# A change to a kernel

A Trainium2 kernel in Tile for eight cores. Each change is traced through the code before it is run; then its result is given, and at the end why.

## The inputs

From the reference program:

~~~python
kernel_name = 'mk_early_fusion_d1_tok_img1024_r4_a06761'
~~~

The reference program's inputs, by name, type and shape, before any split over the cores:

~~~text
x: bfloat16 [16, 3, 96, 96]
txt: bfloat16 [16, 77, 256]
L0_tok_ln1_g: bfloat16 [768]
L0_tok_ln1_b: bfloat16 [768]
L0_tok_W_proj: bfloat16 [768, 256]
L0_tok_b_proj: bfloat16 [256]
L0_tok_ln2_g: bfloat16 [256]
L0_tok_ln2_b: bfloat16 [256]
L0_tok_cls_token: bfloat16 [1, 1, 256]
L0_tok_pos_emb: bfloat16 [1, 37, 256]
L0_attn_w_attn: bfloat16 [768, 256]
L0_attn_w_proj: bfloat16 [256, 256]
L0_ffn_gate_w: bfloat16 [256, 8]
L0_ffn_w1: bfloat16 [8, 256, 1024]
L0_ffn_b1: bfloat16 [8, 1024]
L0_ffn_w2: bfloat16 [8, 1024, 256]
L0_ffn_b2: bfloat16 [8, 256]
~~~

## The kernel

This version passes the check below.

~~~python
import numpy as np
import ml_dtypes
import concourse.bass as bass
from concourse import mybir
from concourse.replica_groups import get_cc_xor_peer_info
BF = mybir.dt.bfloat16
F32 = mybir.dt.float32
F16 = mybir.dt.float16
U32 = mybir.dt.uint32
I32 = mybir.dt.int32
AF = mybir.ActivationFunctionType
ALU = mybir.AluOpType
AX = mybir.AxisListType
RANKS = ("core_a", "core_b", "hbm")
T = 114
CAP = 64
ZR = 101
NEG = -1.0e30
GROUP = [list(range(8))]
def input_shard_spec():
    return {
        "x": (RANKS, None, None, None),
        "txt": (RANKS, None, None),
    }
def _consts():
    n = np.arange(128)
    ident = np.eye(128, dtype=np.float32)
    mask = np.where(n[None, :] > n[:, None], NEG, 0.0).astype(np.float32)
    tri = (n[:, None] < n[None, :]).astype(np.float32)
    hm = (n[:, None] // 16 == np.arange(8)[None, :]).astype(np.float32)
    base = np.tile(float(CAP) * np.arange(8, dtype=np.float32), (128, 1))
    return np.concatenate([-ident, mask, tri, hm, base], 1)
def _slots():
    q, e, p = np.meshgrid(np.arange(4), np.arange(8), np.arange(16), indexing="ij")
    return (e * CAP + q * 16 + p).reshape(-1).astype(np.float16)[None].repeat(128, 0)
def kernel(tc, ins, outs):
    nc = tc.nc
    E = mybir.EngineType
    with tc.manual_schedule(engines={E.PE, E.DVE, E.Activation, E.SP}):
        _kernel(tc, nc, ins, outs)
def _kernel(tc, nc, ins, outs):
    V, S, P, PE = nc.vector, nc.scalar, nc.gpsimd, nc.tensor
    E = mybir.EngineType
    out = outs[0]
    g = {k[3:] if k.startswith("L0_") else k: v for k, v in ins.items()}
    cmat = _consts()
    cdram = nc.inline_tensor(cmat.astype(ml_dtypes.bfloat16), "cmat")
    e8_dram = nc.inline_tensor(np.arange(8, dtype=np.uint32)[None].repeat(128, 0), "e8c")
    io_dram = nc.inline_tensor(_slots(), "slotc")
    with tc.sbuf_pool(name="sb", bufs=1) as sb, tc.psum_pool(name="ps", bufs=7) as ps, tc.psum_pool(name="pd", bufs=1) as pd:
        def bank(shape, dt=F32):
            return ps.tile(shape, dt, name="bank", tag="bank")
        def row(ap):
            return ap.rearrange("(a d) -> a d", a=1)
        zero = sb.tile([128, 512], BF, name="zero")
        V.memset(zero[:], 0.0)
        ones = sb.tile([128, 128], BF, name="ones")
        V.memset(ones[:], 1.0)
        dummy = pd.tile([128, 512], F32, name="dummy")
        def warm(n, dep=None):
            for _ in range(n):
                rhs = zero[:] if dep is None else dep
                PE.matmul(dummy[0:128, 0 : rhs.free_size()], lhsT=zero[0 : rhs.partition_size(), 0:128], rhs=rhs, start=True, stop=True)
        x36 = sb.tile([36, 16, 6, 16], BF, name="x36")
        xw = sb.tile([36, 6, 16, 16], BF, name="xw")
        wt = sb.tile([128, 2, 3, 256], BF, name="wt")
        gb = sb.tile([128, 2, 2, 3], BF, name="gb")
        ident = sb.tile([128, 128], BF, name="ident")
        P.memset(ident[:], 1.0)
        P.affine_select(out=ident[:], in_=ident[:], pattern=[[1, 128]], compare_op=ALU.is_equal, fill=0.0, base=0, channel_multiplier=-1)
        epsT = sb.tile([128, 1], F32, name="epsT")
        P.memset(epsT[:], 1e-5)
        xc = sb.tile([128, 2, 3, 2, 64], BF, name="xc")
        xsq = sb.tile([128, 2, 3, 2, 64], BF, name="xsq")
        P.memset(xc[:], 0.0)
        P.memset(xsq[:], 0.0)
        wg = sb.tile([128, 2, 3, 256], F16, name="wg")
        hb = sb.tile([T, 2, 256], BF, name="hb")
        pb = sb.tile([T, 256], BF, name="pb")
        P.memset(pb[:], 0.0)
        cst = sb.tile([128, cmat.shape[1]], BF, name="cst")
        bpr = sb.tile([1, 256], BF, name="bpr")
        g2 = sb.tile([ZR, 256], BF, name="g2")
        wa = sb.tile([128, 6, 256], BF, name="wa")
        wp = sb.tile([128, 2, 256], BF, name="wp")
        gw = sb.tile([128, 2, 8], BF, name="gw")
        iota = sb.tile([T, 512], F16, name="iota")
        e8 = sb.tile([T, 8], U32, name="e8")
        b1n = sb.tile([8, 128], BF, name="b1n")
        b2r = sb.tile([1, 256], BF, name="b2r")
        w1 = sb.tile([128, 2, 1024], BF, name="w1")
        w2 = sb.tile([128, 8, 256], BF, name="w2")
        e01 = sb.tile([1, 2], BF, name="e01")
        P.memset(e01[:, 0:1], 0.0)
        P.memset(e01[:, 1:2], 1.0)
        S.preload_act_table_set("natural_log_exp_and_others")
        nc.sync.dma_start(out=x36[:].rearrange("p i w j -> p (i w j)"), in_=g["x"].rearrange("b c (h i) v -> (b c h) (i v)", i=16))
        nc.scalar.dma_start(out=gb[:, 0], in_=g["tok_ln1_g"].rearrange("(a p c) -> p a c", a=2, c=3))
        nc.sync.dma_start(out=wt[:].rearrange("p a c e -> p a (c e)"), in_=g["tok_W_proj"].rearrange("(a p c) e -> p a (c e)", a=2, c=3))
        nc.sync.dma_start(out=gb[:, 1], in_=g["tok_ln1_b"].rearrange("(a p c) -> p a c", a=2, c=3))
        nc.sync.dma_start(out=bpr[:], in_=row(g["tok_b_proj"]))
        nc.sync.dma_start(out=wa[:], in_=g["attn_w_attn"].rearrange("(j p) c -> p j c", p=128))
        nc.sync.dma_start(out=hb[37:T], in_=g["txt"].rearrange("b t d -> t b d"))
        nc.sync.dma_start(out=hb[0:1], in_=g["tok_cls_token"][0].unsqueeze(1).to_broadcast([1, 2, 256]))
        nc.sync.dma_start(out=hb[1:37], in_=g["tok_ln2_b"].rearrange("(a b d) -> a b d", a=1, b=1).to_broadcast([36, 2, 256]))
        nc.sync.dma_start(out=pb[0:37], in_=g["tok_pos_emb"][0])
        nc.sync.dma_start(out=g2[:], in_=row(g["tok_ln2_g"]).to_broadcast([ZR, 256]))
        nc.sync.dma_start(out=cst[:], in_=cdram[:, :])
        nc.sync.dma_start(out=wp[:], in_=g["attn_w_proj"].rearrange("(j p) c -> p j c", p=128))
        nc.sync.dma_start(out=gw[:], in_=g["ffn_gate_w"].rearrange("(k p) e -> p k e", p=128))
        nc.sync.dma_start(out=iota[:], in_=io_dram[0:T, :])
        nc.sync.dma_start(out=e8[:], in_=e8_dram[0:T, :])
        ex = bass.ds(nc.sync.partition_id(), 1)
        nc.sync.dma_start(out=b1n[:], in_=g["ffn_b1"][ex].rearrange("a (j p) -> (a j) p", p=128))
        nc.sync.dma_start(out=b2r[:], in_=g["ffn_b2"][ex])
        nc.sync.dma_start(out=w1[:], in_=g["ffn_w1"][ex].rearrange("a (k p) f -> p (a k) f", p=128))
        nc.sync.dma_start(out=w2[:], in_=g["ffn_w2"][ex].rearrange("a (k p) f -> p (a k) f", p=128))
        nident = cst[:, 0:128]
        mask = cst[:, 128:256]
        tri = cst[:, 256:384]
        hm = cst[:, 384:392]
        base = cst[:, 392:400]
        warm(7)
        xv = x36[:].rearrange("p i w j -> p w i j")
        V.tensor_copy(xw[:, 0:3], xv[:, 0:3])
        S.copy(xw[:, 3:5], xv[:, 3:5])
        P.tensor_copy(xw[:, 5:6], xv[:, 5:6])
        gf = sb.tile([128, 6], F32, name="gf")
        V.tensor_copy(gf[:], gb[:, 0].rearrange("p a c -> p (a c)"))
        xt_ps = [bank([128, 3, 2, 6, 6]) for _ in range(2)]
        for ih in range(2):
            for w in range(6):
                PE.matmul(
                    xt_ps[ih][:, :, :, :, w].rearrange("p c b h -> p b c h"),
                    lhsT=xw[:, w, ih * 8 : ih * 8 + 8, :].rearrange("p i j -> p (i j)"),
                    rhs=ident[0:36, 0:36].rearrange("p (b c h) -> p b c h", b=2, c=3),
                    start=True,
                    stop=True,
                )
        warm(2)
        def scale_w(eng, j):
            ih, c = j // 3, j % 3
            if eng is S:
                S.mul(wg[:, ih, c, :], wt[:, ih, c, :], gf[:, j : j + 1])
            else:
                V.tensor_scalar(wg[:, ih, c, :], wt[:, ih, c, :], gf[:, j : j + 1], None, op0=ALU.mult)
        def xin(t, ih):
            return t[:, ih].rearrange("p c b n -> p (c b) n")[:, :, 1:37], xt_ps[ih][:].rearrange("p c b h w -> p (c b) (h w)")
        scale_w(V, 0)
        V.tensor_copy(*xin(xc, 0))
        S.activation(*xin(xsq, 1), AF.Square)
        V.tensor_copy(*xin(xc, 1))
        S.activation(*xin(xsq, 0), AF.Square)
        for j in (1, 2, 3):
            scale_w(V, j)
        for j in (4, 5):
            scale_w(S, j)
        def tok(t, j):
            return t[:, j // 3, j % 3].rearrange("p b n -> p (b n)")[:, 0:ZR]
        su_ps = bank([ZR, 2])
        for j in range(6):
            PE.matmul(su_ps[:, 0:1], lhsT=tok(xc, j), rhs=ones[:, 0:1], start=(j == 0), stop=(j == 5))
        for j in range(6):
            PE.matmul(su_ps[:, 1:2], lhsT=tok(xsq, j), rhs=ones[:, 0:1], start=(j == 0), stop=(j == 5))
        z_ps = bank([ZR, 256])
        for j in range(6):
            PE.matmul(z_ps[:], lhsT=tok(xc, j), rhs=wg[:, j // 3, j % 3, :], start=(j == 0), stop=False)
        waT = sb.tile([128, 2, 768], BF, name="waT")
        def wa_t(half, c):
            t_ps = bank([128, 3, 128], BF)
            for jj in range(3):
                PE.transpose(t_ps[:, jj, :], wa[:, half * 3 + jj, c * 128 : c * 128 + 128], ident[:])
            return lambda: S.copy(waT[:, c, half * 384 : half * 384 + 384], t_ps[:].rearrange("p a b -> p (a b)"))
        gv_ps = bank([2, 256])
        for j in range(6):
            PE.matmul(gv_ps[:], lhsT=gb[:, :, j // 3, j % 3], rhs=wt[:, j // 3, j % 3, :], start=(j == 0), stop=False)
        PE.matmul(gv_ps[:], lhsT=e01[:], rhs=bpr[:], start=False, stop=True)
        wa_e = []
        st = sb.tile([ZR, 8], F32, name="st")
        sr = sb.tile([ZR, 2], F16, name="sr")
        var, vr0, l1, is2, nh1, s2 = (st[:, i : i + 1] for i in range(6))
        V.tensor_copy(st[:, 6:8], su_ps[:])
        V.tensor_tensor(s2, st[:, 6:7], st[:, 6:7], op=ALU.mult)
        V.tensor_scalar(sr[:, 0:1], st[:, 6:7], -1.0 / 768, None, op0=ALU.mult)
        V.scalar_tensor_tensor(vr0, s2, -1.0 / 768, st[:, 7:8], op0=ALU.mult, op1=ALU.add)
        V.tensor_scalar(var, vr0, 0.0, None, op0=ALU.max)
        S.activation(l1, var, AF.Ln, bias=epsT[0:ZR], scale=1.0 / 768)
        S.activation(sr[:, 1:2], l1, AF.Exp, scale=0.5)
        S.activation(is2, l1, AF.Exp, scale=-1.0)
        V.tensor_scalar(nh1, l1, -0.5, None, op0=ALU.mult)
        gv = sb.tile([2, 256], F16, name="gv")
        S.copy(gv[:], gv_ps[:])
        id16 = sb.tile([128, 128], F16, name="id16")
        P.tensor_copy(id16[:], ident[:])
        r_ps = bank([2, ZR], F16)
        PE.transpose(r_ps[:], sr[:], id16[0:ZR, 0:ZR])
        srT = sb.tile([2, ZR], F16, name="srT")
        V.tensor_copy(srT[:], r_ps[:])
        wa_e.append(wa_t(0, 0))
        wa_e.append(wa_t(0, 1))
        PE.matmul(z_ps[:], lhsT=srT[:], rhs=gv[:], start=False, stop=True)
        wa_e[0]()
        wa_e.append(wa_t(1, 0))
        wa_e.append(wa_t(1, 1))
        h = sb.tile([T, 2, 256], F32, name="h")
        P.tensor_tensor(h[:], hb[:], pb[:].unsqueeze(1).to_broadcast([T, 2, 256]), op=ALU.add)
        P.memset(g2[0:1], 0.0)
        P.memset(g2[64:65], 0.0)
        bs = sb.tile([ZR, 6], F32, name="bs")
        mv = sb.tile([ZR, 4], F32, name="mv")
        V.bn_stats(bs[:], z_ps[:])
        V.bn_aggr(mv[:, 0:2], bs[:])
        S.activation(mv[:, 2:3], mv[:, 1:2], AF.Ln, bias=epsT[0:ZR], scale=is2)
        S.activation(mv[:, 3:4], mv[:, 2:3], AF.Exp, scale=-0.5, bias=nh1)
        wa_e[1]()
        wa_e[2]()
        zg = sb.tile([ZR, 256], F32, name="zg")
        V.scalar_tensor_tensor(zg[:], z_ps[:], mv[:, 0:1], g2[:], op0=ALU.subtract, op1=ALU.mult)
        wpT = sb.tile([128, 2, 264], F16, name="wpT")
        wp_ps = bank([128, 2, 2, 128], BF)
        for c in range(2):
            for jj in range(2):
                PE.transpose(wp_ps[:, c, jj, :], wp[:, jj, c * 128 : c * 128 + 128], ident[:])
        cm_ps = bank([128, 8])
        for k in range(2):
            PE.matmul(cm_ps[:], lhsT=ones[:], rhs=gw[:, k, :], start=(k == 0), stop=(k == 1))
        gwc = sb.tile([128, 2, 8], F32, name="gwc")
        gwb = sb.tile([128, 2, 8], F16, name="gwb")
        for k in range(2):
            V.scalar_tensor_tensor(gwc[:, k, :], cm_ps[:], -1.0 / 256, gw[:, k, :], op0=ALU.mult, op1=ALU.add)
        xn = sb.tile([T, 2, 256], F16, name="xn")
        xnT = sb.tile([128, 2, 2, T], F16, name="xnT")
        lst = [(sb.tile([T, 6], F32, name=f"lb{b}"), sb.tile([T, 4], F32, name=f"lm{b}")) for b in range(2)]
        def add_h(b):
            V.scalar_tensor_tensor(h[0:37, b, :], zg[64 * b : 64 * b + 37, :], mv[64 * b : 64 * b + 37, 3:4], h[0:37, b, :], op0=ALU.mult, op1=ALU.add)
        def stats(b):
            V.bn_stats(lst[b][0][:], h[:, b, :])
        def aggr(b):
            V.bn_aggr(lst[b][1][:, 0:2], lst[b][0][:])
        def rstd(mm, n):
            S.activation(mm[:, 2:3], mm[:, 1:2], AF.Ln, bias=epsT[0:n], scale=1.0)
            S.activation(mm[:, 3:4], mm[:, 2:3], AF.Exp, scale=-0.5)
        hmx = sb.tile([128, 8, T], F16, name="hmx")
        P.tensor_copy(hmx[:], hm.unsqueeze(2).to_broadcast([128, 8, T]))
        id32 = sb.tile([128, 128], F32, name="id32")
        P.tensor_copy(id32[:], ident[:])
        own = [sb.tile([T, 256], BF, name=f"own{b}") for b in range(2)]
        allf = [sb.tile([T, 7, 256], BF, name=f"allf{b}") for b in range(2)]
        for b in range(2):
            P.memset(allf[b][:], 0.0)
        qT = sb.tile([128, 2, 2, T], F16, name="qT")
        kT = sb.tile([128, 2, 2, T], F16, name="kT")
        kx = sb.tile([128, 2, 2, 8, T], F16, name="kx")
        va = sb.tile([T, 2, 16, 17], F16, name="va")
        P.memset(va[:, :, :, 16:17], 1.0)
        hl = sb.tile([T, 2, 8], F32, name="hl")
        hT = sb.tile([128, 2, 2, T], F32, name="hT")
        def normed(b):
            V.tensor_scalar(xn[:, b, :], h[:, b, :], lst[b][1][:, 0:1], lst[b][1][:, 3:4], op0=ALU.subtract, op1=ALU.mult)
            t_ps = bank([128, 2, 128], F16)
            for c in range(2):
                PE.transpose(t_ps[:, c, 0:T], xn[:, b, c * 128 : c * 128 + 128], id16[0:T, 0:T])
            if b == 0:
                return lambda: V.tensor_copy(xnT[:, :, b, :], t_ps[:, :, 0:T])
            return lambda: S.copy(xnT[:, :, b, :], t_ps[:, :, 0:T])
        def h_t(b):
            t_ps = bank([128, 2, 128])
            for c in range(2):
                PE.transpose(t_ps[:, c, 0:T], h[:, b, c * 128 : c * 128 + 128], id32[0:T, 0:T])
            return lambda: S.copy(hT[:, b], t_ps[:, :, 0:T])
        def h_logits(b):
            l_ps = bank([T, 8])
            for c in range(2):
                PE.matmul(l_ps[:], lhsT=hT[:, b, c, :], rhs=gwc[:, c, :], start=(c == 0), stop=(c == 1))
            V.tensor_copy(hl[:, b, :], l_ps[:])
        def keys(b):
            k_ps = bank([128, 2, T])
            for hc in range(2):
                for c in range(2):
                    PE.matmul(k_ps[:, hc, :], lhsT=waT[:, c, 256 + hc * 128 : 384 + hc * 128], rhs=xnT[:, c, b], start=(c == 0), stop=(c == 1))
            S.copy(kT[:, b], k_ps[:])
        def queries(b):
            q_ps = bank([128, 2, T])
            for hc in range(2):
                for c in range(2):
                    PE.matmul(q_ps[:, hc, :], lhsT=waT[:, c, hc * 128 : hc * 128 + 128], rhs=xnT[:, c, b], start=(c == 0), stop=(c == 1))
            S.mul(qT[:, b], q_ps[:], 0.25)
        def values(b):
            v_ps = bank([T, 256])
            for c in range(2):
                PE.matmul(v_ps[:], lhsT=xnT[:, c, b, :], rhs=waT[:, c, 512:768], start=(c == 0), stop=(c == 1))
            S.copy(va[:, b, :, 0:16], v_ps[:].rearrange("p (h d) -> p h d", h=16))
        def mk_kx(b, hc, eng=V):
            eng.tensor_tensor(kx[:, b, hc], kT[:, b, hc].unsqueeze(1).to_broadcast([128, 8, T]), hmx[:], op=ALU.mult)
        warm(4)
        add_h(0)
        stats(0)
        aggr(0)
        add_h(1)
        rstd(lst[0][1], T)
        hT_e = h_t(0)
        warm(2)
        stats(1)
        wa_e[3]()
        xn_e = normed(0)
        aggr(1)
        rstd(lst[1][1], T)
        V.tensor_copy(gwb[:], gwc[:])
        hT_e()
        xn_e()
        warm(1)
        keys(0)
        xn_e = normed(1)
        xn_e()
        queries(0)
        hT_e = h_t(1)
        mk_kx(0, 0)
        keys(1)
        queries(1)
        mk_kx(0, 1)
        hT_e()
        mx = sb.tile([T, 2, 4, 4], BF, name="mx")
        pT = sb.tile([T, 2, 16, T], F16, name="pT")
        pM = sb.tile([T, 2, 16, T], F16, name="pM")
        on = sb.tile([T, 2, 256], F16, name="on")
        rec = sb.tile([T, 2, 16], F32, name="rec")
        oT = sb.tile([128, 2, 2, T], F16, name="oT")
        h2 = sb.tile([T, 2, 256], F32, name="h2")
        lg = sb.tile([T, 2, 8], F32, name="lg")
        o_ps = [None, None]
        jk = sb.tile([T, 4, T], BF, name="jk")
        def pass1(u):
            b, qd = u // 4, u % 4
            hc, e0 = qd // 2, (qd % 2) * 4
            s_ps = bank([T, 4, T])
            if u < 3:
                PE.matmul(s_ps[:], lhsT=ident[0:T, 0:T], rhs=mask[0:T, 0:T].unsqueeze(1).to_broadcast([T, 4, T]), start=True, stop=False)
            PE.matmul(s_ps[:], lhsT=qT[:, b, hc, :], rhs=kx[:, b, hc, e0 : e0 + 4, :], start=(u >= 3), stop=True)
            if u < 3:
                V.tensor_reduce(mx[:, b, qd, :], s_ps[:], axis=AX.X, op=ALU.max)
            else:
                for e in range(4):
                    V.tensor_tensor_reduce(jk[:, e, :], s_ps[:, e, :], mask[0:T, 0:T], scale=1.0, scalar=NEG, op0=ALU.add, op1=ALU.max, accum_out=mx[:, b, qd, e : e + 1])
        def pass2(u, parts=1, between=None):
            b, qd = u // 4, u % 4
            hc, e0, n = qd // 2, (qd % 2) * 4, 4 // parts
            for p in range(parts):
                st_ps = bank([T, n, T])
                for e in range(p * n, p * n + n):
                    PE.matmul(st_ps[:, e - p * n, :], lhsT=kx[:, b, hc, e0 + e, :], rhs=qT[:, b, hc, :], start=True, stop=False)
                    PE.matmul(st_ps[:, e - p * n, :], lhsT=mx[:, b, qd, e : e + 1].to_broadcast([T, T]), rhs=nident[0:T, 0:T], start=False, stop=True)
                sl = slice(qd * 4 + p * n, qd * 4 + p * n + n)
                S.activation(pT[:, b, sl, :], st_ps[:], AF.Exp)
                if p == 0 and between:
                    between()
                P.affine_select(out=pM[:, b, sl, :], in_=pT[:, b, sl, :], pattern=[[0, n], [1, T]], compare_op=ALU.is_ge, fill=0.0, base=0, channel_multiplier=-1)
        def pv(u):
            b, qd = u // 4, u % 4
            if qd == 0:
                o_ps[b] = bank([T, 16, 17])
            for e in range(4):
                hh = qd * 4 + e
                PE.matmul(o_ps[b][:, hh, :], lhsT=pM[:, b, hh, :], rhs=va[:, b, hh, :], start=True, stop=True)
        def norm(b):
            V.reciprocal(rec[:, b, :], o_ps[b][:, :, 16])
            V.tensor_tensor(on[:, b, :].rearrange("p (h d) -> p h d", h=16), o_ps[b][:, :, 0:16], rec[:, b, :].unsqueeze(2).to_broadcast([T, 16, 16]), op=ALU.mult)
        def o_t(b):
            t_ps = bank([128, 2, 128], F16)
            for c in range(2):
                PE.transpose(t_ps[:, c, 0:T], on[:, b, c * 128 : c * 128 + 128], id16[0:T, 0:T])
            S.copy(oT[:, b], t_ps[:, :, 0:T])
        def proj(b):
            y_ps = bank([T, 264])
            for c in range(2):
                PE.matmul(y_ps[:], lhsT=oT[:, b, c, :], rhs=wpT[:, c, :], start=(c == 0), stop=(c == 1))
            return y_ps
        pass1(0)
        mk_kx(1, 1, P)
        values(0)
        pass1(1)
        wg_ps = bank([128, 2, 8])
        for c in range(2):
            for k in range(2):
                PE.matmul(wg_ps[:, c, :], lhsT=wp[:, k, c * 128 : c * 128 + 128], rhs=gwb[:, k, :], start=(k == 0), stop=(k == 1))
        pass1(2)
        mk_kx(1, 0)
        S.copy(wpT[:, :, 0:256], wp_ps[:].rearrange("p c a b -> p c (a b)"))
        V.tensor_copy(wpT[:, :, 256:264], wg_ps[:])
        pass2(0)
        pass1(3)
        values(1)
        pass2(1)
        pass1(4)
        pass2(2)
        pass1(5)
        pv(0)
        pass2(3)
        pass1(6)
        pv(1)
        pass2(4)
        pass1(7)
        pv(2)
        pass2(5)
        pv(3)
        norm(0)
        pass2(6)
        pass2(7, 2, lambda: o_t(0))
        pv(4)
        h_logits(0)
        y0 = proj(0)
        pv(5)
        pv(6)
        bt_ps = bank([128, 8], BF)
        PE.transpose(bt_ps[:], b1n[:], ident[0:8, 0:8])
        b1 = sb.tile([128, 8], F32, name="b1")
        m8 = sb.tile([T, 2, 8], F32, name="m8")
        ix = sb.tile([T, 2, 8], U32, name="ix")
        oh = sb.tile([T, 2, 8], BF, name="oh")
        D = sb.tile([T, 2, 512], F16, name="D")
        Dr = sb.tile([T, 2, 512], F16, name="Dr")
        xn2 = sb.tile([T, 2, 256], F16, name="xn2")
        rk = sb.tile([T, 2], F32, name="rk")
        junk = sb.tile([T, 2, 8], F32, name="junk")
        pr = sb.tile([T, 2, 4], F32, name="pr")
        sm = [sb.tile([T, 4], F32, name=f"sm{b}") for b in range(2)]
        sbn = [sb.tile([T, 6], F32, name=f"sbn{b}") for b in range(2)]
        def route(b, y_ps):
            V.tensor_tensor(lg[:, b, :], y_ps[:, 256:264], hl[:, b, :], op=ALU.add)
            V.tensor_tensor(h2[:, b, :], y_ps[:, 0:256], h[:, b, :], op=ALU.add)
            V.max(m8[:, b, :], lg[:, b, :])
        def route2(b):
            V.bn_stats(sbn[b][:], h2[:, b, :])
            V.max_index(ix[:, b, :], m8[:, b, :], lg[:, b, :])
            V.bn_aggr(sm[b][:, 0:2], sbn[b][:])
            V.tensor_tensor(oh[:, b, :], e8[:], ix[:, b, 0:1].to_broadcast([T, 8]), op=ALU.is_equal)
            V.tensor_scalar(xn2[:, b, :], h2[:, b, :], sm[b][:, 0:1], None, op0=ALU.subtract)
            rstd(sm[b], T)
        def slots(b):
            c_ps = bank([T, 8])
            PE.matmul(c_ps[:], lhsT=ones[0:1, 0:T], rhs=base[0:1, :], start=True, stop=False)
            if b == 1:
                PE.matmul(c_ps[:], lhsT=ones[0:T, 0:T], rhs=oh[:, 0, :], start=False, stop=False)
            PE.matmul(c_ps[:], lhsT=tri[0:T, 0:T], rhs=oh[:, b, :], start=False, stop=True)
            V.scalar_tensor_tensor(junk[:, b, :], c_ps[:], 1.0, oh[:, b, :], op0=ALU.mult, op1=ALU.mult, accum_out=rk[:, b : b + 1])
            V.tensor_scalar(Dr[:, b, :], iota[:], rk[:, b : b + 1], sm[b][:, 3:4], op0=ALU.is_equal, op1=ALU.mult)
        def prob(b):
            V.scalar_tensor_tensor(pr[:, b, 0:1], m8[:, b, 0:1], -1.0, sm[b][:, 3:4], op0=ALU.mult, op1=ALU.mult)
            S.activation(junk[:, b, :], lg[:, b, :], AF.Exp, bias=pr[:, b, 0:1], scale=sm[b][:, 3:4], accum_out=pr[:, b, 1:2])
        xd = sb.tile([128, 8, 2, 4, 16], F16, name="xd")
        d_ps = [None, None]
        def dispatch(b):
            for c in range(2):
                if b == 0:
                    d_ps[c] = bank([128, 4, 8, 16])
                PE.matmul(d_ps[c][:], lhsT=xn2[:, b, c * 128 : c * 128 + 128], rhs=Dr[:, b, :], start=(b == 0), stop=(b == 1))
        U = sb.tile([128, 2, 4, T], F16, name="U")
        def u_t(b):
            u_ps = bank([128, 4, T], F16)
            for q in range(4):
                PE.transpose(u_ps[:, q, :], D[:, b, q * 128 : q * 128 + 128], id16[0:T, 0:T])
            return u_ps
        route(0, y0)
        pv(7)
        norm(1)
        h_logits(1)
        warm(1)
        o_t(1)
        route2(0)
        slots(0)
        P.tensor_scalar(D[:, 0, :], iota[:], rk[:, 0:1], None, op0=ALU.is_equal)
        y1 = proj(1)
        dispatch(0)
        route(1, y1)
        V.tensor_copy(b1[:], bt_ps[:])
        route2(1)
        prob(0)
        warm(2, xn2[:, 0, :])
        slots(1)
        warm(2)
        dispatch(1)
        for c in range(2):
            src = d_ps[c][:].rearrange("p q e s -> p e q s")
            if c == 0:
                V.tensor_copy(xd[:, :, c], src)
            else:
                S.copy(xd[:, :, c], src)
        prob(1)
        S.preload_act_table_set("gelu_and_others")
        ya = [bank([128, 256]) for _ in range(4)]
        for q in range(4):
            PE.matmul(ya[q][:], lhsT=ones[0:1, :], rhs=b2r[:], start=True, stop=False)
        warm(1, xd[:, :, 0])
        V.tensor_scalar(D[:, 1, :], iota[:], rk[:, 1:2], None, op0=ALU.is_equal)
        u_ps = [u_t(b) for b in range(2)]
        for b in range(2):
            V.tensor_copy(U[:, b], u_ps[b][:])
        n_ps = bank([1, 8])
        for b in range(2):
            PE.matmul(n_ps[:], lhsT=ones[0:T, 0:1], rhs=oh[:, b, :], start=(b == 0), stop=(b == 1))
        most = sb.tile([1, 1], I32, name="most")
        V.tensor_reduce(most[:], n_ps[:], axis=AX.X, op=ALU.max)
        for b in range(2):
            V.reciprocal(pr[:, b, 2:3], pr[:, b, 1:2])
        ov = out.rearrange("(r b) t d -> t b r d", b=2)
        xr = sb.tile([128, 8, 2, 64], F16, name="xr")
        yd = sb.tile([128, 4, 256], BF, name="yd")
        yr = sb.tile([128, 4, 256], BF, name="yr")
        with tc.collective(replica_groups=GROUP, shared_outs=[xr[:], yr[:], allf[0][:], allf[1][:]], sems=4) as cc:
            s1, s2, s3, s4 = cc.sems
            n1 = cc.remote_dma_broadcast_einops(
                xr[:].rearrange("p r k c -> p r (k c)"), xd[:].rearrange("p r k q c -> p r (k q c)"), remote_sem=s1, rearrange="R p S c -> S p R c"
            )
            cc.wait_inc(s1, n1, acquire=[xr[:]])
            hT2 = sb.tile([128, 8, 4, 8, 16], BF, name="hT2")
            warm(1)
            def second(f, q):
                PE.matmul(ya[q][:], lhsT=hT2[:, f, q].rearrange("a r p -> a (r p)"), rhs=w2[:, f, :], start=False, stop=(f == 7))
            for f in range(8):
                f_ps = bank([128, 8, 4, 16])
                for k in range(2):
                    PE.matmul(f_ps[:], lhsT=w1[:, k, f * 128 : f * 128 + 128], rhs=xr[:, :, k, :], start=(k == 0), stop=(k == 1))
                S.activation(hT2[:, f].rearrange("a q r p -> a r q p"), f_ps[:], AF.Gelu, bias=b1[:, f : f + 1])
                if f >= 2:
                    for q in range(4):
                        second(f - 2, q)
            for q in range(4):
                second(6, q)
                second(7, q)
                if q % 2 == 0:
                    V.tensor_copy(yd[:, q, :], ya[q][:])
                else:
                    S.copy(yd[:, q, :], ya[q][:])
            n2 = cc.remote_dma_broadcast_einops(yr[:], yd[:], remote_sem=s2, rearrange="R (S p) q c -> S (R p) q c")
            cc.wait_inc(s2, n2, acquire=[yr[:]])
            full = nc.values_load(most[0:1, 0:1], engines=[E.PE, E.DVE, E.Activation, E.SP, E.Pool], min_val=0, max_val=2 * T)
            with tc.If(full > CAP, preferred_fallthrough_block=False):
                fx = sb.tile([128, 2, 2, T], F16, name="fx")
                for b in range(2):
                    V.tensor_scalar(xn2[:, b, :], xn2[:, b, :], sm[b][:, 3:4], None, op0=ALU.mult)
                    t_ps = bank([128, 2, T], F16)
                    for c in range(2):
                        PE.transpose(t_ps[:, c, :], xn2[:, b, c * 128 : c * 128 + 128], id16[0:T, 0:T])
                    V.tensor_copy(fx[:, :, b], t_ps[:])
                fb1 = sb.tile([8, 128], BF, name="fb1")
                fb2 = sb.tile([1, 256], BF, name="fb2")
                fbt = sb.tile([128, 8], F32, name="fbt")
                fw1 = sb.tile([128, 2, 1024], BF, name="fw1")
                fw2 = sb.tile([128, 8, 256], BF, name="fw2")
                fh = sb.tile([128, 8, 2, T], BF, name="fh")
                co = sb.tile([T, 2], F32, name="co")
                ne = sb.tile([T, 1], F32, name="ne")
                ef = sb.tile([T, 2], F32, name="ef")
                V.tensor_copy(ef[:], ix[:, :, 0])
                V.memset(ne[:], 0.0)
                with tc.For_i(0, 8, 1) as e:
                    es = bass.ds(e, 1)
                    nc.sync.dma_start(out=fb1[:], in_=g["ffn_b1"][es].rearrange("a (j p) -> (a j) p", p=128))
                    nc.sync.dma_start(out=fb2[:], in_=g["ffn_b2"][es])
                    nc.sync.dma_start(out=fw1[:], in_=g["ffn_w1"][es].rearrange("a (k p) f -> p (a k) f", p=128))
                    nc.sync.dma_start(out=fw2[:], in_=g["ffn_w2"][es].rearrange("a (k p) f -> p (a k) f", p=128))
                    t_ps = bank([128, 8], BF)
                    PE.transpose(t_ps[:], fb1[:], ident[0:8, 0:8])
                    V.tensor_copy(fbt[:], t_ps[:])
                    for f in range(8):
                        f_ps = bank([128, 2, T])
                        for k in range(2):
                            PE.matmul(f_ps[:], lhsT=fw1[:, k, f * 128 : f * 128 + 128], rhs=fx[:, k], start=(k == 0), stop=(k == 1))
                        S.activation(fh[:, f], f_ps[:], AF.Gelu, bias=fbt[:, f : f + 1])
                    for b in range(2):
                        y_ps = bank([T, 256])
                        PE.matmul(y_ps[:], lhsT=ones[0:1, 0:T], rhs=fb2[:], start=True, stop=False)
                        for f in range(8):
                            PE.matmul(y_ps[:], lhsT=fh[:, f, b, :], rhs=fw2[:, f, :], start=False, stop=(f == 7))
                        V.tensor_scalar(co[:, b : b + 1], ef[:, b : b + 1], ne[:], pr[:, b, 2:3], op0=ALU.is_equal, op1=ALU.mult)
                        V.scalar_tensor_tensor(h2[:, b, :], y_ps[:], co[:, b : b + 1], h2[:, b, :], op0=ALU.mult, op1=ALU.add)
                    V.tensor_scalar(ne[:], ne[:], 1.0, None, op0=ALU.add)
                for b in range(2):
                    V.memset(pr[:, b, 2:3], 0.0)
            warm(5, hT2[:, 7])
            for b in range(2):
                c_ps = bank([T, 256])
                for q in range(4):
                    PE.matmul(c_ps[:], lhsT=U[:, b, q, :], rhs=yr[:, q, :], start=(q == 0), stop=(q == 3))
                V.scalar_tensor_tensor(own[b][:], c_ps[:], pr[:, b, 2:3], h2[:, b, :], op0=ALU.mult, op1=ALU.add)
                nc.sync.dma_start(out=ov[:, b, 0], in_=own[b][:])
            for arm in tc.SwitchCoreId([E.Pool], n=512):
                me = arm.logical % 8
                if me:
                    to = get_cc_xor_peer_info(arm.logical, me, node_id_4=arm.node_id_4)
                    for b, sem in enumerate((s3, s4)):
                        cc.remote_dma(allf[b][:, me - 1, :], own[b][:], remote_sem=sem, pid=to.peer_pid, routing_id=to.peer_routing_id, dma_engine_mask=to.peer_dma_mask)
                else:
                    masks = [get_cc_xor_peer_info(arm.logical ^ r, r, node_id_4=arm.node_id_4).peer_dma_mask for r in range(1, 8)]
                    for b, sem in enumerate((s3, s4)):
                        cc.wait_inc(sem, sum(m.bit_count() for m in masks), acquire=[allf[b][:]])
        nc.sync.dma_start(out=ov[:, 0, 1:8], in_=allf[0][:])
        nc.scalar.dma_start(out=ov[:, 1, 1:8], in_=allf[1][:])
~~~

## The check

Each version is built for the chip and then run in the instruction-level simulator with its race detector on. The run must end, and the outputs must be finite and agree with the reference within bounds. A version can fail by a data race, a semaphore race, a deadlock, NaN or inf, wrong values, a read of memory that it has not written, or a refusal by the build. The simulator fills memory that was never written with NaN and refuses most reads of bytes that still belong to an earlier tile. Tile gives a tile its slot at its first write; tiles of one tag take their slots in the order in which the code first writes them, while other ready work may be reordered; a deadlock over slots is found when the kernel is built.

## Change 1, to the kernel above

~~~diff
--- before.py
+++ after.py
@@ -13,7 +13,8 @@
 AX = mybir.AxisListType
 RANKS = ("core_a", "core_b", "hbm")
 T = 114
-CAP = 64
+SLOTS = 64
+CAP = 63
 ZR = 101
 NEG = -1.0e30
 GROUP = [list(range(8))]
@@ -28,11 +29,11 @@
     mask = np.where(n[None, :] > n[:, None], NEG, 0.0).astype(np.float32)
     tri = (n[:, None] < n[None, :]).astype(np.float32)
     hm = (n[:, None] // 16 == np.arange(8)[None, :]).astype(np.float32)
-    base = np.tile(float(CAP) * np.arange(8, dtype=np.float32), (128, 1))
+    base = np.tile(float(SLOTS) * np.arange(8, dtype=np.float32), (128, 1))
     return np.concatenate([-ident, mask, tri, hm, base], 1)
 def _slots():
     q, e, p = np.meshgrid(np.arange(4), np.arange(8), np.arange(16), indexing="ij")
-    return (e * CAP + q * 16 + p).reshape(-1).astype(np.float16)[None].repeat(128, 0)
+    return (e * SLOTS + q * 16 + p).reshape(-1).astype(np.float16)[None].repeat(128, 0)
 def kernel(tc, ins, outs):
     nc = tc.nc
     E = mybir.EngineType
@@ -245,6 +246,8 @@
         id32 = sb.tile([128, 128], F32, name="id32")
         P.tensor_copy(id32[:], ident[:])
         own = [sb.tile([T, 256], BF, name=f"own{b}") for b in range(2)]
+        yd = sb.tile([128, 4, 256], BF, name="yd")
+        P.memset(yd[:, 3, :], 0.0)
         allf = [sb.tile([T, 7, 256], BF, name=f"allf{b}") for b in range(2)]
         for b in range(2):
             P.memset(allf[b][:], 0.0)
@@ -462,13 +465,14 @@
         route(0, y0)
         pv(7)
         norm(1)
+        warm(3)
+        o_t(1)
         h_logits(1)
-        warm(1)
-        o_t(1)
         route2(0)
         slots(0)
         P.tensor_scalar(D[:, 0, :], iota[:], rk[:, 0:1], None, op0=ALU.is_equal)
         y1 = proj(1)
+        warm(2)
         dispatch(0)
         route(1, y1)
         V.tensor_copy(b1[:], bt_ps[:])
@@ -476,6 +480,8 @@
         prob(0)
         warm(2, xn2[:, 0, :])
         slots(1)
+        for b in range(2):
+            PE.matmul(d_ps[1][:, 3, :, 15], lhsT=ones[0:T, :], rhs=oh[:, b, :], start=False, stop=False)
         warm(2)
         dispatch(1)
         for c in range(2):
@@ -486,10 +492,10 @@
                 S.copy(xd[:, :, c], src)
         prob(1)
         S.preload_act_table_set("gelu_and_others")
-        ya = [bank([128, 256]) for _ in range(4)]
-        for q in range(4):
+        ya = [bank([128, 256]) for _ in range(3)]
+        for q in range(3):
             PE.matmul(ya[q][:], lhsT=ones[0:1, :], rhs=b2r[:], start=True, stop=False)
-        warm(1, xd[:, :, 0])
+        warm(4)
         V.tensor_scalar(D[:, 1, :], iota[:], rk[:, 1:2], None, op0=ALU.is_equal)
         u_ps = [u_t(b) for b in range(2)]
         for b in range(2):
@@ -503,7 +509,6 @@
             V.reciprocal(pr[:, b, 2:3], pr[:, b, 1:2])
         ov = out.rearrange("(r b) t d -> t b r d", b=2)
         xr = sb.tile([128, 8, 2, 64], F16, name="xr")
-        yd = sb.tile([128, 4, 256], BF, name="yd")
         yr = sb.tile([128, 4, 256], BF, name="yr")
         with tc.collective(replica_groups=GROUP, shared_outs=[xr[:], yr[:], allf[0][:], allf[1][:]], sems=4) as cc:
             s1, s2, s3, s4 = cc.sems
@@ -511,21 +516,37 @@
                 xr[:].rearrange("p r k c -> p r (k c)"), xd[:].rearrange("p r k q c -> p r (k q c)"), remote_sem=s1, rearrange="R p S c -> S p R c"
             )
             cc.wait_inc(s1, n1, acquire=[xr[:]])
-            hT2 = sb.tile([128, 8, 4, 8, 16], BF, name="hT2")
+            hT2 = sb.tile([128, 8, 3, 8, 16], BF, name="hT2")
+            big = sb.tile([1, 1], I32, name="big")
+            V.tensor_reduce(big[:], xr[0:1, :, 1, 63], axis=AX.X, op=ALU.max)
             warm(1)
             def second(f, q):
                 PE.matmul(ya[q][:], lhsT=hT2[:, f, q].rearrange("a r p -> a (r p)"), rhs=w2[:, f, :], start=False, stop=(f == 7))
             for f in range(8):
-                f_ps = bank([128, 8, 4, 16])
+                f_ps = bank([128, 8, 3, 16])
                 for k in range(2):
-                    PE.matmul(f_ps[:], lhsT=w1[:, k, f * 128 : f * 128 + 128], rhs=xr[:, :, k, :], start=(k == 0), stop=(k == 1))
+                    PE.matmul(f_ps[:], lhsT=w1[:, k, f * 128 : f * 128 + 128], rhs=xr[:, :, k, 0:48], start=(k == 0), stop=(k == 1))
                 S.activation(hT2[:, f].rearrange("a q r p -> a r q p"), f_ps[:], AF.Gelu, bias=b1[:, f : f + 1])
                 if f >= 2:
-                    for q in range(4):
+                    for q in range(3):
                         second(f - 2, q)
-            for q in range(4):
+            for q in range(3):
                 second(6, q)
                 second(7, q)
+            last = nc.values_load(big[0:1, 0:1], engines=[E.PE, E.DVE, E.Activation], min_val=0, max_val=1000)
+            with tc.If(last > 48, preferred_fallthrough_block=False):
+                hT3 = sb.tile([128, 8, 8, 16], BF, name="hT3")
+                for f in range(8):
+                    f_ps = bank([128, 8, 16])
+                    for k in range(2):
+                        PE.matmul(f_ps[:], lhsT=w1[:, k, f * 128 : f * 128 + 128], rhs=xr[:, :, k, 48:64], start=(k == 0), stop=(k == 1))
+                    S.activation(hT3[:, f], f_ps[:], AF.Gelu, bias=b1[:, f : f + 1])
+                y_ps = bank([128, 256])
+                PE.matmul(y_ps[:], lhsT=ones[0:1, :], rhs=b2r[:], start=True, stop=False)
+                for f in range(8):
+                    PE.matmul(y_ps[:], lhsT=hT3[:, f].rearrange("a r p -> a (r p)"), rhs=w2[:, f, :], start=False, stop=(f == 7))
+                V.tensor_copy(yd[:, 3, :], y_ps[:])
+            for q in range(3):
                 if q % 2 == 0:
                     V.tensor_copy(yd[:, q, :], ya[q][:])
                 else:
~~~

### Trace

1. The hunks in order.
- `SLOTS = 64` now feeds `base` and `_slots`, and `CAP` becomes 63, which only `full > CAP` still reads.
- `yd` moves up, and Pool clears `yd[:, 3, :]`.
- `o_t(1)` is traced before `h_logits(1)`, with more `warm` calls.
- Two matmuls write `d_ps[1][:, 3, :, 15]` between `slots(1)` and `dispatch(1)`.
- `ya` shrinks to three banks, and `warm(1, xd[:, :, 0])` becomes `warm(4)`.
- `hT2` drops to 3 quarters. `big` is reduced from `xr[0:1, :, 1, 63]`.
- The first layer reads `0:48`.
- A new `tc.If(last > 48)` computes the fourth quarter through `hT3`, `f_ps` and `y_ps`, and writes `yd[:, 3, :]`. The evacuation loop covers q 0..2.

2. Slot arithmetic. `base` holds 0, 64, …, 448, which bf16 holds exactly. `_slots` gives e*64 + q*16 + p, up to 511, exact in fp16. `rk` is base plus the exclusive count from `tri`, plus the batch 0 total for b=1. A token of rank 62 in expert 2 gets 190: q=3, p=14. Slot 63 is reached only by rank 63, which needs 64 tokens. Then `most` is at least 64 and `full > 63` holds. So slot 63 carries no token that survives unless the exact path runs.

3. Does the count land where it is read? `d_ps[c]` is `[128, 4, 8, 16]`, so `[:, 3, :, 15]` is 8 columns, one per expert, with step 16, at q=3, s=15. `xd[:, e, 1, 3, 15]` receives it through the rearranged copy. `xr` has k and then 64 columns, and 3*16+15 = 63, so `xr[0:1, :, 1, 63]` is that count from each of the 8 sources. Shapes: lhsT `ones[0:T, :]` is [114,128], rhs `oh[:, b, :]` is [114,8], output [128,8].

4. Accumulation bits. `dispatch(0)` issues `start=(b == 0)` into each `d_ps[c]` over all 512 columns, which clears the bank's bits and sets every column. The two count matmuls have `start=False`, so they add. The Trainium skill's PSUM page says a matmul without the first flag adds where the bit is set, and that PSUM writes land in issue order. `dispatch(1)` also adds. No other group uses that bank, because live tiles do not share one. The strided output covers only its own columns. The mix of bf16 operands here and fp16 operands in `dispatch` meets only in fp32 PSUM.

5. Are the operands written by then? `oh[:, 0]` comes from `route2(0)` and `oh[:, 1]` from `route2(1)`, both traced earlier on DVE; `slots(1)` already reads both. `d_ps[1]` was first written in `dispatch(0)`. Nothing in DVE's path up to `oh` waits for these matmuls.

6. Does the count stay exact? `Dr` is zero at slot 63 when no rank reaches 63, and `xn2` is finite, so `dispatch` adds 0. A count up to 63 is exact in fp16. If a source overflows, a feature value may be added to its own count, or to the next expert's when an overflow runs that far. Suspicion: could this pull a needed count of, say, 50 below 49? It affects only the overflowing source's entry. That core has `full > CAP`, recomputes all its tokens into `h2`, and sets `pr[:, b, 2:3]` to zero. Other sources have their own entries in the max. The remaining effect is finite.

7. Threshold. Count 48 fills slots 0..47, which the three quarters cover. Count 49 fills slot 48, and `last > 48` is true. A core that skips sends `yd[:, 3, :]` as zeros, and no source outside the exact path has a one in its `U` there. When the branch is taken, slot 63 pushes a count through the expert as a feature: at most 228 times weight sums, finite, and, outside the exact path, multiplied by a zero in `U`.

8. The first layer, f=0: rhs `xr[:, :, k, 0:48]` is 8 runs of 48, and the output `[8, 3, 16]` is 384 contiguous fp32 in one bank, the same traversal. The activation output `a q r p -> a r q p` matches r, q, p. `second(f, q)` takes `hT2[:, f, q]`, 128 columns in order r, p. f=0 and 1 only fill; f=2 runs `second(0, q)`; f=7 runs `second(5, q)`; the tail runs 6 and 7 with stop at 7. `ya[3]` is nowhere used. `warm(5, hT2[:, 7])` now streams 384 columns into `dummy[0:128, 0:384]`; every element of `hT2[:, 7]` is written by the f=7 activation.

9. The branch body. Output `[128, 8, 16]` meets rhs `xr[:, :, k, 48:64]`, 8 by 16. `hT3[:, f]` is written before the `y_ps` matmuls read it. The `y_ps` group opens with the bias under `start=True` and closes at f=7. Row order is r*16+p, as for the other quarters, so `yd[:, 3, :]` has the layout that `yr` expects. Gelu's set was selected by `S.preload_act_table_set("gelu_and_others")`, and `S.copy` is a filler function present in every set.

10. Is `yd[:, 3, :]` ever unwritten or raced? Pool's `P.memset(yd[:, 3, :], 0.0)` targets SBUF, which Pool may write. The conditional DVE copy overlaps it, and Tile tracks that write after write. The broadcast reads all four quarters after both. On the untaken side the memset has supplied the bytes.

11. The branch's engines. The body issues only on PE, DVE and Activation, and `values_load` names exactly those three. The later `full` branch lists all five, and it includes DMAs on SP. Could the sender of `yd`, outside this branch, wait for a tick that a skipped copy never gives? Tile generates the semaphores around an `If` scheduled as a unit, and no printed line sets them. How it balances an untaken branch for an engine outside the list is not shown, so this stays a residual risk.

12. The new reduce reads SBUF fp16 with step 128 elements, at 2-byte alignment, and writes int32. It is a max, so it accumulates nothing. `V.tensor_reduce(big...)` follows `cc.wait_inc(s1, n1, acquire=[xr[:]])`. Bounds 0..1000 contain 228 plus a normalised feature; a negative maximum would need every source's count near zero.

13. Bank slots, seven in all. After `xd` is copied, three `ya`, two `u_ps` and `n_ps` make six. In the first layer three `ya` leave four for `f_ps`. In the branch the three `ya` stay live, `f_ps` is released by each activation, and `y_ps` by the DVE copy, so a free slot always comes back.

14. The reorder. PE runs `pv(7)`, warm, the transposes of `o_t(1)` after DVE's `norm(1)`, then `h_logits(1)`. DVE runs `norm(1)`, the `hl` copy, then `route2(0)`. Activation copies `oT` before the `rstd` of `route2(0)`. Every wait points backwards, and `hT[:, 1]` was written long before. The extra `warm` calls write only `dummy`, which is never read, from `zero`. `hT2` gives up 2 KiB per partition and `hT3` takes 2 KiB.

15. Weighing. No certain fault appears. The riskiest new access is the conditional write of `yd[:, 3, :]` before the broadcast; the Pool memset covers the untaken path. The three-engine branch with outside consumers is the remaining doubt, as a hang. The forecast is a pass.

Verdict before the run: it passes the check (chance of passing: 77 in 100).

### Result

The version deadlocked.

~~~text
concourse.bass_interp.DeadlockException: Deadlock detected!
Tile bank_789 (needed by I-787, BassTileConditionalBlock from kernel.py::537) is waiting for a slot of tag 'bank' (without tag= or offset=, a tile's tag is its name) of pool 'ps' (bufs=7); only 3 of that tag's slots are held (by bank_678, bank_679, bank_680), but this control-flow block can't start until as many are free as its body uses.
If the tiles on a line above must be live at the same time, raise bufs= for their tag or give some of them another tag.
Core 0, ins I-832, InstTensorCopy from kernel.py::551 deadlocked waiting for instruction I-787, BassTileConditionalBlock from kernel.py::537 to start in instruction I-832
Core 0, ins I-833, InstTensorCopy from kernel.py::553 deadlocked waiting for instruction I-787, BassTileConditionalBlock from kernel.py::537 to start in instruction I-833
Core 0, ins I-834, InstTensorCopy from kernel.py::551 deadlocked waiting for instruction I-832, InstTensorCopy from kernel.py::551 to start in instruction I-834
Core 0, ins I-835, InstRemoteDMABroadcastHostgenTriggerAnt from kernel.py::554 deadlocked waiting for instruction I-834, InstTensorCopy from kernel.py::551 to complete in instruction I-835
Core 0, ins I-835, InstRemoteDMABroadcastHostgenTriggerAnt from kernel.py::554 deadlocked waiting for instruction I-831, InstTensorCopy from kernel.py::548 to complete in instruction I-835
Core 0, ins I-835, InstRemoteDMABroadcastHostgenTriggerAnt from kernel.py::554 deadlocked waiting for instruction I-833, InstTensorCopy from kernel.py::553 to complete in instruction I-835
Core 0, ins I-835, InstRemoteDMABroadcastHostgenTriggerAnt from kernel.py::554 deadlocked waiting for instruction I-832, InstTensorCopy from kernel.py::551 to complete in instruction I-835
Core 0, ins I-836, InstRemoteWaitInc from kernel.py::555 deadlocked waiting for instruction I-835, InstRemoteDMABroadcastHostgenTriggerAnt from kernel.py::554 to complete in instruction I-836
[cut]
~~~

## Trying a fix

The message says that the block I-787, line 537, wants `bank_789`, while three `bank` slots are held and the block cannot start until as many are free as its body uses. The held `bank_678` to `bank_680` are likely the three `ya`. The body writes eight `f_ps` and one `y_ps`, nine tiles, so it likely reserves all seven slots; four are free. The copies that release `ya`, among them I-832 and I-833, are traced after the `If` and wait for I-787 to start. Step 13 counted reuse inside the branch, not the demand at its entry. The new `tc.If` before the evacuation loop set this off. A repair must release the three `ya` first; moving their copies ahead keeps the body whole. The `full` branch already stands behind such copies. The message is cut after I-836.

~~~diff
--- before.py
+++ after.py
@@ -534,4 +534,8 @@
                 second(6, q)
                 second(7, q)
+                if q % 2 == 0:
+                    V.tensor_copy(yd[:, q, :], ya[q][:])
+                else:
+                    S.copy(yd[:, q, :], ya[q][:])
             last = nc.values_load(big[0:1, 0:1], engines=[E.PE, E.DVE, E.Activation], min_val=0, max_val=1000)
             with tc.If(last > 48, preferred_fallthrough_block=False):
@@ -547,9 +551,4 @@
                     PE.matmul(y_ps[:], lhsT=hT3[:, f].rearrange("a r p -> a (r p)"), rhs=w2[:, f, :], start=False, stop=(f == 7))
                 V.tensor_copy(yd[:, 3, :], y_ps[:])
-            for q in range(3):
-                if q % 2 == 0:
-                    V.tensor_copy(yd[:, q, :], ya[q][:])
-                else:
-                    S.copy(yd[:, q, :], ya[q][:])
             n2 = cc.remote_dma_broadcast_einops(yr[:], yd[:], remote_sem=s2, rearrange="R (S p) q c -> S (R p) q c")
             cc.wait_inc(s2, n2, acquire=[yr[:]])
~~~

Each `ya[q]` now gets its last matmul and then its copy before `last` is loaded. The copies wait only for work traced before the block, so all seven `bank` slots can be free at its entry, as they are for the `full` branch, whose body also uses more than seven tiles. The copies write other quarters of `yd` than the branch does. The remaining risk is a second fault behind the deadlock, chiefly in the three-engine branch or its count. Chance of passing: 85 in 100.

The patched version passed the check.

The run confirms that the deadlock at the new `If` is gone once the three `ya` are copied out first; the patched version was not run on a chip. The patch cures the fault for the check. That the block reserves all seven slots remains an inference. The change stays whole. The sentence that a repair must release the three `ya` first was too strict: a body that uses no more than the four free `bank` slots was another place to mend.

## Why change 1 failed

The rule that decides the case is in the message: a control-flow block starts only when as many slots of a tag are free as its body uses. Slots still held for reads placed after the block do not count, and here, under `tc.manual_schedule`, those reads wait for the block, so the cycle closes.

Before the change these lines were safe because no `If` stood between the matmuls into `ya` and the copies that release it. The `full > CAP` branch also calls `bank` in loops, but there every `ya` has been copied out first and no bank need be held at its start.

On a chip. The build stops while the instructions are being ordered, so no program exists and nothing reaches a chip.

The trace in hindsight. Step 13 went wrong. It counted rightly that three live `ya` leave four slots, then let the branch recycle as straight-line code does: "`f_ps` is released by each activation, and `y_ps` by the DVE copy, so a free slot always comes back." It assumed without checking that a block may start while its body's later tiles still lack slots. An `If` schedules everything inside as a discrete unit.

The printed code showed the danger: a body with two `bank` calls, one of them in a loop of eight, `ya` live across it, and the only readers that free `ya` placed after it.

Step 11 looked at the right block and feared a hang, but over the engine list and an untaken branch. The patched version keeps that three-engine list and passed, so that doubt was not this fault. Steps 3 to 9 on counts and layout stand on recount. Step 2 has one harmless slip: an expert's slot 63 is also reached by rank 127 of the expert before it, as the spill in step 6 implies. That too needs more than 63 tokens, so `full > CAP` still holds.

To carry over. When a `tc.If` whose body uses none of the held tiles is put among live tiles of a pool tag, subtract the slots held across it from `bufs` and compare the rest with the slots that the whole body uses, which are at most `bufs` however many tiles it draws, since the block needs them free before it starts. Check also whether the reads that would free the held slots come only after the block.
